# A change to a kernel

A Trainium2 kernel in raw Bass. Each change is traced through the code before it is run; then its result is given, and at the end why.

## The inputs

The reference program's inputs, by name, type and shape:

~~~text
x: float32 [4, 256, 256]
ctx_2048: float32 [4, 256, 256]
mask_Bx1xS2_ff0: float32 [4, 1, 256]
mask_1xSxS2_ff0: float32 [1, 256, 256]
g_xattn: float32 [4]
g_ffn: float32 [4]
L0_ffn_weight: float32 [256, 256]
L1_ffn_wg: float32 [32, 256]
L1_ffn_w1: float32 [32, 256, 96]
L1_ffn_v1: float32 [32, 256, 96]
L1_ffn_w2: float32 [32, 96, 256]
L2_xattn_Wq: float32 [256, 2048]
L2_xattn_bq: float32 [2048]
L2_xattn_Wk: float32 [256, 512]
L2_xattn_bk: float32 [512]
L2_xattn_Wv: float32 [256, 512]
L2_xattn_bv: float32 [512]
L2_xattn_Wo: float32 [2048, 256]
L2_xattn_qn_w: float32 [128]
L2_xattn_kn_w: float32 [128]
L2_ffn_router_logits: float32 [256, 8]
L2_ffn_gating_einsum: float32 [8, 2, 256, 256]
L2_ffn_linear: float32 [8, 256, 256]
L2_ffn_per_expert_scale: float32 [8]
L2_ffn_router_scale: float32 [256]
L3_xattn_ln_w: float32 [256]
L3_xattn_ln_b: float32 [256]
L3_xattn_wq: float32 [2048, 256]
L3_xattn_wq_scale: float32 []
L3_xattn_q_in_scale: float32 [256]
L3_xattn_wqx: float32 [2048, 256]
L3_xattn_wqx_scale: float32 []
L3_xattn_qx_in_scale: float32 [256]
L3_xattn_wk: float32 [1024, 256]
L3_xattn_wk_scale: float32 []
L3_xattn_k_in_scale: float32 [256]
L3_xattn_wv: float32 [1024, 256]
L3_xattn_wv_scale: float32 []
L3_xattn_v_in_scale: float32 [256]
L3_xattn_w_kv_x: float32 [2048, 256]
L3_xattn_qln_w: float32 [128]
L3_xattn_qln_b: float32 [128]
L3_xattn_kln_w: float32 [128]
L3_xattn_kln_b: float32 [128]
L3_xattn_qxln_w: float32 [128]
L3_xattn_qxln_b: float32 [128]
L3_xattn_kxln_w: float32 [128]
L3_xattn_kxln_b: float32 [128]
L3_xattn_wproj: float32 [256, 4096]
L3_xattn_proj_w_scale: float32 []
L3_xattn_proj_in_scale: float32 []
L3_xattn_proj_smooth: float32 [4096]
L3_ffn_wa: float32 [256, 16]
L3_ffn_rg: float32 [16, 256, 128]
L3_ffn_rgb: float32 [16, 128]
L3_ffn_rw1: float32 [16, 256, 128]
L3_ffn_rb1: float32 [16, 128]
L3_ffn_rw2: float32 [16, 128, 256]
L3_ffn_rb2: float32 [16, 256]
L3_ffn_sg: float32 [2, 256, 128]
L3_ffn_sgb: float32 [2, 128]
L3_ffn_sw1: float32 [2, 256, 128]
L3_ffn_sb1: float32 [2, 128]
L3_ffn_sw2: float32 [2, 128, 256]
L3_ffn_sb2: float32 [2, 256]
~~~

## The kernel

This version passes the check below. Parts that the changes do not touch are left out, as marked.

~~~python
import numpy as np
import concourse.bass as bass
import concourse.mybir as mybir
from contextlib import ExitStack
F32 = mybir.dt.float32
BF16 = mybir.dt.bfloat16
I32 = mybir.dt.int32
F32R = mybir.dt.float32r
U32 = mybir.dt.uint32
U16 = mybir.dt.uint16
ALU = mybir.AluOpType
ACT = mybir.ActivationFunctionType
AX = mybir.AxisListType
P = 128
B, S, D = 4, 256, 256
NT = B * S // P
KB = D // P
TB = S // P
NTOK = B * S
HALF = 512
# ... lines 21 to 25 left out
HEADS = 16
# ... lines 27 to 32 left out
COL, _at = {}, 0
for _name, _n in COLS:
    COL[_name] = (_at, _at + _n)
    _at += _n
NCOL = _at
class Steps:
    def __init__(self, eng, sem):
        self.eng, self.sem, self.base, self.k = eng, sem, 0, 0
    def mark(self, ins):
        ins.then_inc(self.sem, 1)
        self.k += 1
    def wait(self):
        self.eng.wait_ge(self.sem, self.base + self.k)
# ... lines 46 to 48 left out
    def leave(self, trips):
# ... lines 50 to 59 stand in the diff
        self.biased = kinds[0] == "rms"
        self.fp8 = not self.biased
        self.rounds, self.total = len(kinds), len(kinds) * HEADS
# ... lines 63 to 72 left out
        self.normed = [u for u in range(len(self.units)) if self.units[u][2] != "v"]
# ... lines 74 to 78 left out
        self.ring = 3 if self.biased else 2
        self.end = starts[-1] + HEADS + self.out_lag
    def loaded(self, u):
        _, b, what, _, _ = self.units[u]
# ... lines 83 to 88 left out
        _, b, what, j, n = self.units[u]
# ... lines 90 to 115 left out
    def projection(self, b, what, n):
        return max(i for i, u in enumerate(self.projected) if self.units[u][1:3] == (b, what) and
                   self.units[u][4] == n) + 1
# ... lines 119 to 125 stand in the diff
MID_CROSS = [(kb, n) for n in range(4) for kb in range(KB)]
# ... lines 127 to 134 left out
KV_LATE_AT = ((-5, -4, -3), (-5, -4, -4, -3, -3, -2))
# ... lines 136 to 141 stand in the diff
def build(nc, T, out, we_dram, kv_first, kv_cross):
    ctx = ExitStack()
    with ctx:
        def sb(name, shape, dt=F32, where=ctx):
            return where.enter_context(nc.sbuf_tensor(name, shape, dt))
        def sem(name):
            return ctx.enter_context(nc.semaphore(name))
        x_tok = sb("x_tok", [P, NT, D])
        h_feat = sb("h_feat", [P, KB, NTOK])
        c_feat = sb("c_feat", [P, KB, NTOK])
        ident = sb("ident", [P, P])
# ... lines 153 to 155 left out
        cols = sb("cols", [P, NCOL])
        rcols = sb("rcols", [P, NCOL])
        qcols = sb("qcols", [P, COL["smooth"][0]])
        gate = sb("gate", [P, 8])
# ... lines 160 to 162 left out
        iota_f = sb("iota_f", [P, 16])
# ... lines 164 to 170 left out
        wg1 = sb("wg1", [P, KB, 32])
# ... lines 172 to 177 stand in the diff
        with ExitStack() as a:
            wo_raw = sb("wo_raw", [P, HEADS, D], where=a)
        w_high, w_low = ({n: sb(f"w{n}_{part}", shape, F32R) for n, shape in wshapes} for part in ("high", "low"))
        with ExitStack() as a:
            h_tok = sb("h_tok", [P, NT, D], where=a)
# ... lines 183 to 221 left out
        with ExitStack() as a:
# ... lines 223 to 232 left out
            with ExitStack() as a2:
                we_t = sb("we_t", [18, NTOK], where=a2)
            sb("we_t_hold", [18, NTOK], where=a)
            h_hi = sb("h_hi", [P, KB, NTOK], F32R, where=a)
            h_lo = sb("h_lo", [P, KB, NTOK], F32R, where=a)
            w13_hi = [sb(f"w13_hi{i}", [P, KB * 2 * 256], F32R, where=a) for i in range(2)]
            w2_hi = [sb(f"w2_hi{i}", [P, 2, D], F32R, where=a) for i in range(2)]
            with ExitStack() as low:
                w13 = [sb(f"w13_{i}", [P, KB * 2 * 256], where=low) for i in range(2)]
                w2 = [sb(f"w2_{i}", [P, 2, D], where=low) for i in range(2)]
# ... lines 243 to 249 stand in the diff
            lgx = sb("lgx", [P, NT, 32], where=a)
            ex = sb("ex", [P, NT, 32], where=a)
# ... lines 252 to 257 left out
        with ExitStack() as a:
            sb("h_hold", [P, 6, D], where=a)
            h_late = sb("h_late", [P, NT, D], where=a)
        with ExitStack() as a:
# ... lines 262 to 287 left out
            usum = [sb(f"usum{i}", [P, 4], where=a) for i in range(2)]
            uve = [sb(f"uve{i}", [P, 4], where=a) for i in range(2)]
            urs = [sb(f"urs{i}", [P, 4], where=a) for i in range(2)]
            wmean = [sb(f"wmean{i}", [P, 4], where=a) for i in range(2)]
# ... lines 292 to 297 stand in the diff
        gate_ready = sem("gate_ready")
        dve_step, pool_step, act_step = sem("dve_step"), sem("pool_step"), sem("act_step")
        source_step_done, round_step_done = sem("source_step_done"), sem("round_step_done")
        ln_var, ln_rstd, h_ready = sem("ln_var"), sem("ln_rstd"), sem("h_ready")
        h_hi_ready, h_split = sem("h_hi_ready"), sem("h_split")
        turned, turned_out = sem("turned"), sem("turned_out")
        shift_ready, centred, into_ready, scaled_in = (sem("shift_ready"), sem("centred"), sem("into_ready"),
                                                       sem("scaled_in"))
        rounded, quantised, whole_rounded = sem("rounded"), sem("quantised"), sem("whole_rounded")
        part_turned, part_out, prod_ready, x_added = (sem("part_turned"), sem("part_out"), sem("prod_ready"),
# ... lines 308 to 312 left out
        kv_w_in = sem("kv_w_in")
        kv_ready, kv_copied, kv_stored = sem("kv_ready"), sem("kv_copied"), [sem(f"kv_stored{i}") for i in range(4)]
        keys_in, keys_mid = [sem(f"keys_in{i}") for i in range(3)], sem("keys_mid")
        first_hi = sem("first_hi")
        layer_done = sem("layer_done")
        out_done = sem("out_done")
# ... lines 319 to 330 stand in the diff
        lw = {k: sem(f"l3_{k}") for k in ("w_in", "w_mid", "w_hi", "w_lo", "wo_in", "wo_hi", "wo_lo")}
        for f in (L2X, L3X):
            at[f.name] = {k: sem(f"{f.name}_{k}") for k in
# ... lines 334 to 346 left out
        def row_view(ap):
            return ap.rearrange("b (j p) d -> p (b j) d", p=P)
        def spread(ap, shape):
            return ap.unsqueeze(2).to_broadcast(shape)
        def raw_unit(f, u):
            if f.loaded(u):
                return k_in[(f.loads.index(u) + (len(L2X.loads) if f.fp8 else 0)) % 3][:, :]
            return ps[f.bank(f.projected.index(u))][:, :]
        def run(steps):
            for _ in steps:
                pass
        block = ctx.enter_context(nc.Block())
        @block.sync
        def _(sp):
# ... lines 361 to 493 left out
            def cross_query(n):
                part = (slice(None), slice(None), slice(n * HALF, (n + 1) * HALF))
                sp.wait_ge(at["l3x"]["proj_ready"], L3X.projection(B - 1, "q", n))
# ... lines 497 to 502 stand in the diff
                query_bias(n)
# ... lines 504 to 506 left out
            sp.dma_start(wsets[1]["k"][:, :, :], T["l3s_k"]).then_inc(lw["w_in"], 16)
# ... lines 508 to 520 left out
            sp.wait_ge(at["l3x"]["proj_ready"], L3X.projection(B - 1, "v", 1))
            sp.dma_start(wo_raw[:, :, :], T["l3c_o"]).then_inc(lw["wo_in"], 16)
            for b in range(B, 2 * B):
                for i in range(4 * (b - B), 4 * (b - B) + 4):
                    if i == 4 * (b - B) + 2:
                        values_load_cross(b, 0)
# ... lines 527 to 536 stand in the diff
            st.mark(pool.memset(ident[:, :], 0.0))
            st.mark(pool.memset(ones_col[:, :], 1.0))
# ... lines 539 to 541 left out
            st.wait()
            pool.affine_select(out=ident[:, :], in_=ident[:, :], compare_op=ALU.not_equal, fill=1.0, base=0,
                               pattern=[[-1, P]], channel_multiplier=1).then_inc(const_ready, 1)
# ... lines 545 to 552 stand in the diff
                                       ALU.pow).then_inc(ln_rstd, 1)
            part_scales(4 * B)
            def ln_scale():
                for half in range(2):
                    tiles = slice(half * NT // 2, (half + 1) * NT // 2)
                    n_ln[0] += 1
                    pool.wait_ge(ln_var, n_ln[0])
                    pool.tensor_tensor(rstd[:, tiles], var_eps[:, tiles], neg_half[:, 0:NT // 2],
                                       ALU.pow).then_inc(ln_rstd, 1)
            def attention(f, fill=lambda t: None):
# ... lines 563 to 599 left out
                def first(i, slot):
                    pool.wait_ge(s[f"w13_in{slot}"], i * 16 + 16)
                    if apart and not (isinstance(i, int) and i == 0):
                        pool.wait_ge(s["gu_ready"], (i * 2 + slot - 1) * 2)
                    st.mark(pool.tensor_tensor(w13_hi[slot][:, 0:n13], w13[slot][:, raw13],
                                               ones_col[:, :].to_broadcast([P, n13]), ALU.mult))
                    st.wait()
                    pool.tensor_tensor(w13_lo[slot][:, 0:n13], w13[slot][:, raw13],
                                       w13_hi[slot][:, 0:n13].bitcast(F32), ALU.subtract).then_inc(s["w13_split"], 1)
# ... lines 609 to 637 left out
            def low_output(raw_o, part=slice(0, HEADS), n=1):
                pool.wait_ge(lw["wo_hi"], n)
                pool.tensor_tensor(w_low["o"][:, part, :], raw_o[:, part, :], w_high["o"][:, part, :].bitcast(F32),
                                   ALU.subtract).then_inc(lw["wo_lo"], 1)
            split_weights(L1F)
            part_scales(B)
            run(attention(L2X))
            ln_scale()
# ... lines 646 to 658 stand in the diff
            pe.wait_ge(const_ready, 4)
# ... lines 660 to 671 left out
            def turn(tok, ready, values):
                for half in range(2):
                    turn_half(tok, half, ready, values[half])
            def feat_ready():
                pe.wait_ge(turned_out, 4 * jobs[0])
# ... lines 677 to 819 left out
            def logits(w, E):
                for t in range(NT):
                    for kb in range(KB):
                        mm = pe.matmul(ps[4][:, t * E:(t + 1) * E], h_feat[:, kb, t * P:(t + 1) * P], w[:, kb, :],
                                       start=kb == 0, stop=kb == KB - 1)
                mm.then_inc(logits_ready, 1)
# ... lines 826 to 1056 left out
            packed_experts(L1F)
            run(attention(L2X, begin_late(FIRST_LN, h_tok)))
            turn(h_tok, h_ready, (1, 2))
# ... lines 1060 to 1085 stand in the diff
            st = Steps(act_e, act_step)
            jobs = [0]
            def copy_turned(feat, high=None):
                for c in range(4):
                    act_e.wait_ge(turned, 4 * jobs[0] + c + 1)
                    part = (slice(None), c % 2, slice((c // 2) * HALF, (c // 2 + 1) * HALF))
                    if high is not None:
                        act_e.activation(high[part], ps[c][:, :], ACT.Copy).then_inc(h_hi_ready, 1)
                    act_e.activation(feat[part], ps[c][:, :], ACT.Copy).then_inc(turned_out, 1)
                jobs[0] += 1
# ... lines 1096 to 1099 left out
            def centre_part(k, b, tok=h_tok):
                act_e.wait_ge(shift_ready, k * B + b + 1)
                for t in range(b * TB, (b + 1) * TB):
                    kw = {"scale": rstd[:, t:t + 1]} if k >= 2 else {}
                    ins = act_e.activation(tok[:, t, :], x_tok[:, t, :], ACT.Identity, bias=shift[:, t:t + 1], **kw)
                ins.then_inc(quantised if k >= 3 else centred, 1)
# ... lines 1106 to 1115 left out
            def part(feat, b):
                return feat[:, :, b * S:(b + 1) * S]
            def two(bank):
                return bank[:, :].rearrange("p (k s) -> p k s", k=KB)
# ... lines 1120 to 1280 left out
            def router(E, func, n_in):
                act_e.wait_ge(logit_sub, n_in)
                act_e.activation(ex[:, :, 0:E], lgx[:, :, 0:E], func).then_inc(exp_ready, 1)
# ... lines 1284 to 1336 left out
            def attention(f, fill=lambda t: None):
# ... lines 1338 to 1341 left out
                def square(u):
# ... lines 1343 to 1346 left out
                    elif f.fp8:
                        act_e.wait_ge(s["proj_ready"], f.projected.index(u) + 1)
                    else:
# ... lines 1350 to 1356 stand in the diff
                    p = f.projected.index(u)
# ... lines 1358 to 1360 left out
                    act_e.activation(v_tok[:, j, n * HALF:(n + 1) * HALF], ps[f.bank(p)][:, :],
                                     ACT.Copy).then_inc(s["v_out"], 1)
# ... lines 1363 to 1456 left out
            def high_cross(t):
                late_last(t)
                if t in HIGH_CROSS_AT:
                    n, kb = divmod(HIGH_CROSS_AT.index(t), KB)
                    here = slice(n * HALF, (n + 1) * HALF)
# ... lines 1462 to 1464 left out
                if t in OUT_CROSS_AT:
                    p = OUT_CROSS_AT.index(t)
                    act_e.wait_ge(at["l3x"]["out_ready"], (B - 1) * HEADS + 4 * p + 4)
                    if p == 0:
                        act_e.wait_ge(lw["wo_in"], 32)
# ... lines 1470 to 1482 stand in the diff
            ss, rs = Steps(v, source_step_done), Steps(v, round_step_done)
            def link(ins):
                st.mark(ins)
                st.wait()
            n_ln = [LAST_LN * B]
            def moments(src_tok, half):
                tiles = range(half * NT // 2, (half + 1) * NT // 2)
# ... lines 1490 to 1495 left out
            def variance(src_tok, half):
                moments(src_tok, half)
                tiles = slice(half * NT // 2, (half + 1) * NT // 2)
                v.tensor_scalar(var_eps[:, tiles], mv[:, tiles, 1], EPS, None, ALU.add).then_inc(ln_var, 1)
# ... lines 1500 to 1506 left out
            def layernorm(src_tok, begun=0):
                for half in range(begun, 2):
                    variance(src_tok, half)
                for half in range(2):
                    normalise_half(src_tok, half)
# ... lines 1512 to 1518 left out
            def tiles(b):
                return slice(b * TB, (b + 1) * TB)
# ... lines 1521 to 1524 left out
            def part_moments(k, b):
# ... lines 1526 to 1538 left out
                if k == LAST_LN:
                    ins = v.tensor_scalar(var_eps[:, tiles(b)], mv[:, tiles(b), 1], 1.0 + EPS, EPS * EPS, ALU.mult,
                                          ALU.add)
                else:
# ... lines 1543 to 1549 stand in the diff
                v.wait_ge(centred, k * B + b + 1)
                link(v.tensor_reduce(amax[:, 4 * b:4 * b + 4],
                                     h_tok[:, tiles(b), :].rearrange("p t (k f) -> p (t k) f", k=KB), AX.X, ALU.max,
                                     apply_absolute_value=True))
            def part_scale(k, b):
                here = slice(4 * b, 4 * b + 4)
# ... lines 1556 to 1729 left out
            def logits_in(n, E):
                v.wait_ge(logits_ready, n + 1)
                return ps[4][:, 0:NT * E].rearrange("p (t e) -> p t e", t=NT)
            def topk_weights(E, layer):
                shape = [P, NT, E]
                link(v.tensor_tensor(we[:, :, 0:E], ex[:, :, 0:E], msk[:, :, 0:E], ALU.mult))
                link(v.tensor_reduce(rsum[:, :], we[:, :, 0:E], AX.X, ALU.add))
                link(v.reciprocal(rrec[:, :], rsum[:, :]))
                link(v.tensor_scalar(rrec[:, :], rrec[:, :], gate[:, 4 + layer:5 + layer], None, ALU.mult))
                link(v.tensor_tensor(we[:, :, 0:E], we[:, :, 0:E], spread(rrec[:, :], shape), ALU.mult))
# ... lines 1740 to 1757 left out
            def split_h():
                for c in range(4):
                    splits[0] += 1
                    v.wait_ge(h_hi_ready, splits[0])
                    v.wait_ge(turned_out, split_base[0] + c + 1)
                    part = (slice(None), c % 2, slice((c // 2) * HALF, (c // 2 + 1) * HALF))
                    v.tensor_tensor(h_lo[part], h_feat[part], h_hi[part].bitcast(F32), ALU.subtract)\
                        .then_inc(h_split, 1)
            split_base = [0]
            def experts(f):
# ... lines 1768 to 1773 left out
                def combine(e, slot):
                    for n in range(f.units):
                        v.wait_ge(s["gated_ready"], e * f.units + n + 1)
                        g = gated[n % 2][0:f.F, :]
                        if f.biased:
                            ins = v.scalar_tensor_tensor(g, ps[2 + n % 2][0:f.F, :],
                                                         cols[:, bass.ds(e + COL["up_b"][0], 1)],
                                                         g, ALU.add, ALU.mult)
                        else:
                            ins = v.tensor_tensor(g, ps[2 + n % 2][0:f.F, :], g, ALU.mult)
# ... lines 1784 to 1787 left out
                def add(e, then=lambda c: None):
                    for c in range(4):
# ... lines 1790 to 1792 left out
                        for i in range(2):
                            t = 2 * c + i
                            ins = v.scalar_tensor_tensor(x_tok[:, t, :], ps[4 + c][:, i * D:(i + 1) * D],
# ... lines 1796 to 1899 left out
            def attention(f, gain, fill=lambda t: None):
                s = at[f.name]
                def source_step(b, i, step):
# ... lines 1903 to 1919 left out
                    elif step == 4:
                        ins = v.tensor_tensor(zc[:, :], zb[:, :], mb[:, :], ALU.add)
                    else:
                        if b:
                            v.wait_ge(s["proj_ready"], f.last_use(b - 1, i))
                        ins = v.tensor_tensor(src_e4[i][:, :, :].rearrange("p k s -> p (k s)"), zc[:, :],
# ... lines 1926 to 1942 left out
                def biased(u):
# ... lines 1944 to 1949 left out
                    if r >= f.ring:
                        v.wait_ge(s["turn_ready"], r - f.ring + 1)
                    if what == "q" and b == 0 and n:
                        v.wait_ge(par_in, 16 * 13)
                    bias = bias_q[:, 3 - n, :] if what == "q" else bias_k[:, :]
                    v.tensor_tensor(uraw[r % f.ring][:, :], raw_unit(f, u), bias, ALU.add).then_inc(s["raw_ready"], 1)
# ... lines 1956 to 1963 stand in the diff
                    r = f.unit(u)[4]
                    v.wait_ge(s["rs_ready"], r + 1)
                    shape = [P, 4, P]
                    dst = uraw[r % f.ring][:, :].rearrange("p (h d) -> p h d", h=4)
# ... lines 1968 to 2009 left out
                    v.sem_inc(s["y_added"], 1)
# ... lines 2011 to 2079 left out
            link(v.tensor_tensor(we[:, :, 0:8], we[:, :, 0:8],
                                 cols[:, a:a + 8].unsqueeze(1).to_broadcast([P, NT, 8]), ALU.mult))
            v.sem_inc(we_ready, 1)
            experts(L2F)
# ... lines 2084 to 2089 stand in the diff
                    kb, n = MID_CROSS[MID_CROSS_AT.index(t)]
                    v.wait_ge(lw["w_in"], 16 * (3 + n + 1))
                    centre(wsets[1]["q"], kb, n, lw["w_mid"])
                if t - 1 in HIGH_CROSS_AT:
                    p = HIGH_CROSS_AT.index(t - 1)
                    n, kb = divmod(p, KB)
                    part = (slice(None), kb, slice(n * HALF, (n + 1) * HALF))
                    v.wait_ge(lw["w_hi"], len(HIGH_SELF) + p + 1)
# ... lines 2098 to 2129 stand in the diff
    I = {k: np.asarray(a) for k, a in inputs.items()}
# ... lines 2131 to 2152 left out
        e, _, f = gate.shape
# ... lines 2154 to 2180 left out
    feeds, T = {}, {}
    for name, a in arrays.items():
        feeds["in_" + name] = np.ascontiguousarray(a)
        T[name] = nc.dram_tensor("in_" + name, a.shape, F32, kind="ExternalInput").ap()
# ... lines 2185 to 2190 left out
~~~

## The check

Each version is built for the chip and then run in the instruction-level simulator with its race detector on. The run must end, and the outputs must be finite and agree with the reference within bounds. A version can fail by a data race, a semaphore race, a deadlock, NaN or inf, wrong values, a read of memory that it has not written, or a refusal by the build. The simulator fills memory that was never written with NaN and refuses most reads of bytes that still belong to an earlier tile.

## Change 1, to the kernel above

~~~diff
--- before.py
+++ after.py
@@ -50,10 +50,16 @@
         assert self.k == self.per, (self.sem, self.k, self.per)
         self.base, self.k = self.outer + self.per * trips, 0
 class Ffn:
-    def __init__(self, name, layer, experts, width, blocks, func, biased):
+    def __init__(self, name, layer, experts, width, blocks, func, biased, before=(0, 0, 0)):
         self.name, self.layer, self.E, self.F, self.FB, self.func, self.biased = (
             name, layer, experts, width, blocks, func, biased)
         self.units = 2 * blocks
+        self.items = 2 * experts
+        self.i0, self.u0, self.y0 = before
+    def half(self, i):
+        return i // self.E
+    def y_bank(self, i):
+        return 6 - 2 * self.half(i)
 class Attn:
     def __init__(self, name, kv_heads, kinds, starts):
         self.name, self.KV, self.kinds, self.starts = name, kv_heads, kinds, starts
@@ -119,7 +125,7 @@
 EXPERTS1, WIDTH1 = 32, 96
 L1F = Ffn("l1f", 1, EXPERTS1 * WIDTH1 // P, P, 1, ACT.Silu, False)
 L2F = Ffn("l2f", 2, 8, 128, 2, ACT.Gelu_apprx_tanh, False)
-L3F = Ffn("l3f", 3, 18, 128, 1, ACT.Gelu, True)
+L3F = Ffn("l3f", 3, 18, 128, 1, ACT.Gelu, True, (8, 32, 32))
 L2X = Attn("l2x", 4, ("rms",) * B, (0, 16, 32, 48))
 L3X = Attn("l3x", 8, ("self",) * B + ("cross",) * B, (0, 16, 32, 48, 64, 80, 96, 112))
 MID_SELF = [("q", kb, n) for n in range(4) for kb in range(KB)] + [("k", kb, n) for n in range(2) for kb in range(KB)]
@@ -136,6 +142,8 @@
 KV_LATE_FIRST = (1, 2)
 FIRST_LN, LAST_LN = 4, 5
 OUT_CROSS_AT = (64, 68, 72, 76)
+NEAR_LN = 6
+AHEAD = 2
 HIGH_SELF = [("k", 0, slice(0, 1024)), ("k", 1, slice(0, 1024)), ("q", 0, slice(0, 1024)), ("q", 1, slice(0, 1024)),
              ("v", 0, slice(0, 1024)), ("v", 1, slice(0, 1024)), ("q", 0, slice(1024, 2048)),
              ("q", 1, slice(1024, 2048))]
@@ -172,6 +180,7 @@
         wg2 = sb("wg2", [P, KB, 8])
         wg3 = sb("wg3", [P, KB, 16])
         down_b = sb("down_b", [18, D])
+        we = sb("we", [P, NT, 32])
         wshapes = [("k", [P, KB, 1024]), ("v", [P, KB, 1024]), ("q", [P, KB, 2048]), ("o", [P, HEADS, D])]
         with ExitStack() as a:
             wsets = [{n: sb(f"w{n}{i}", shape, where=a) for n, shape in wshapes} for i in range(2)]
@@ -243,7 +252,6 @@
             w13_lo = [sb(f"w13_lo{i}", [P, KB * 2 * 256], F32R, where=a) for i in range(2)]
             w2_lo = [sb(f"w2_lo{i}", [P, 2, D], F32R, where=a) for i in range(2)]
             gated = [sb(f"gated_{i}", [P, HALF], where=a) for i in range(2)]
-            we = sb("we", [P, NT, 32], where=a)
         with ExitStack() as a:
             sb("act_hold", [P, 2, NTOK], where=a)
             lg = sb("lg", [P, NT, 32], where=a)
@@ -292,6 +300,35 @@
             nmax = [sb(f"nmax{i}", [P, 2], where=a) for i in range(3)]
             psums = [sb(f"psums{i}", [P, 2], where=a) for i in range(3)]
             prec = [sb(f"prec{i}", [P, 2], where=a) for i in range(3)]
+        def near(name, kb, shape, dt=F32):
+            with ExitStack() as a:
+                sb(f"{name}_hold", [P, kb * 256], where=a)
+                return sb(name, shape, dt, where=a)
+        last_sq = [near(f"last_sq{i}", 18 + 2 * i, [P, HALF]) for i in range(2)]
+        squares = {"l2x": sq, "l3x": last_sq}
+        h_near = near("h_near", 2, [P, NT, D])
+        near_hi = [near("near_hi0", 14, [P, KB, HALF], F32R), near("near_hi1", 62, [P, KB, HALF], F32R)]
+        near_lo = [near("near_lo0", 18, [P, KB, HALF], F32R), near("near_lo1", 10, [P, KB, HALF], F32R)]
+        near_gated = [near(f"near_gated{i}", 28 + 2 * i, [P, HALF]) for i in range(2)]
+        last_act_hi = [near(f"last_act_hi{i}", kb, [P, 1, HALF], F32R) for i, kb in enumerate((32, 34, 73))]
+        last_act_lo = [near(f"last_act_lo{i}", kb, [P, 1, HALF], F32R) for i, kb in enumerate((36, 38, 77))]
+        last_w13 = [near(f"last_w13_{i}", 83 + 2 * i, [P, KB * 2 * P]) for i in range(2)]
+        last_w13_hi = [near(f"last_w13_hi{i}", 87 + 2 * i, [P, KB * 2 * P], F32R) for i in range(2)]
+        last_w13_lo = [near(f"last_w13_lo{i}", 91 + 2 * i, [P, KB * 2 * P], F32R) for i in range(2)]
+        last_w2 = [near(f"last_w2_{i}", 22 + i, [P, 1, D]) for i in range(2)]
+        last_w2_hi = [near(f"last_w2_hi{i}", 95 + i, [P, 1, D], F32R) for i in range(2)]
+        last_w2_lo = [near(f"last_w2_lo{i}", 4 + i, [P, 1, D], F32R) for i in range(2)]
+        with ExitStack() as a:
+            sb("near_router_hold", [P, 68 * 256], where=a)
+            near_lgx = sb("near_lgx", [P, NT, 32], where=a)
+            near_ex = sb("near_ex", [P, NT, 32], where=a)
+            near_msk = sb("near_msk", [P, NT, 32], where=a)
+            near_top8 = sb("near_top8", [P, NT, 8], where=a)
+            near_idx8 = sb("near_idx8", [P, NT, 8], U32, where=a)
+            near_idxf = sb("near_idxf", [P, NT, 8], where=a)
+            near_sum = sb("near_sum", [P, NT], where=a)
+            near_rec = sb("near_rec", [P, NT], where=a)
+        near_we_t = near("near_we_t", 44, [18, NTOK])
         ps = [ctx.enter_context(nc.psum_tensor(f"ps{i}", [P, HALF], F32)) for i in range(8)]
         x_in, c_in, par_in = [sem("x_in0"), sem("x_in1")], sem("c_in"), sem("par_in")
         const_ready = sem("const_ready")
@@ -319,12 +356,15 @@
         logits_ready, logit_sub, exp_ready = sem("logits_ready"), sem("logit_sub"), sem("exp_ready")
         we_ready, we_turned, we_t_ready, bias_prod = (sem("we_ready"), sem("we_turned"),
                                                       sem("we_t_ready"), sem("bias_prod"))
+        near_hi_ready, near_split = sem("near_hi_ready"), sem("near_split")
+        bias_added = sem("bias_added")
         fs = {}
-        for f in (L1F, L2F, L3F):
+        for f in (L1F, L2F):
             fs[f.name] = {k: sem(f"{f.name}_{k}") for k in
                           ("w13_in0", "w13_in1", "w2_in0", "w2_in1", "w13_split", "w2_split", "gu_ready",
                            "gated_ready", "prod_done", "hi_ready", "act_ready",
                            "y_ready", "y_added")}
+        fs["l3f"] = {**fs["l2f"], "w13_hi": sem("l3f_w13_hi"), "w2_hi": sem("l3f_w2_hi")}
         at = {}
         fp8_only = ("src_ready", "sum_ready", "o_all", "v_out")
         rms_only = ("raw_ready", "w_in")
@@ -497,6 +537,28 @@
                 if n:
                     sp.wait_ge(lw["w_in"], 16 * (3 + n))
                 sp.dma_start(wsets[1]["q"][part], T["l3c_q"][part]).then_inc(lw["w_in"], 16)
+            def store_half(f, half):
+                sp.wait_ge(fs[f.name]["y_added"], f.y0 + (half + 1) * f.E * 2)
+                sp.dma_start(row_view(out[half * B // 2:(half + 1) * B // 2]),
+                             x_tok[:, half * NT // 2:(half + 1) * NT // 2, :]).then_inc(out_done, 16)
+            def last_weights(f):
+                s = fs[f.name]
+                def first(i):
+                    if i >= 2:
+                        sp.wait_ge(s["w13_split"], f.i0 + i - 1)
+                    sp.dma_start(last_w13[i % 2][:, :], T["l3f_w13"][i % f.E]).then_inc(s[f"w13_in{i % 2}"], 16)
+                def second(i):
+                    if i >= 2:
+                        sp.wait_ge(s["w2_split"], f.i0 + i - 1)
+                    sp.dma_start(last_w2[i % 2][:, :, :], T["l3f_w2"][i % f.E]).then_inc(s[f"w2_in{i % 2}"], 16)
+                sp.wait_ge(at["l3x"]["norm_ready"], len(L3X.normed))
+                for i in range(f.items + 2):
+                    if i < f.items:
+                        first(i)
+                    if i >= 2:
+                        second(i - 2)
+                    if i == f.E + 6:
+                        store_half(f, 0)
             packed_weights(L1F)
             sp.wait_ge(layer_done, 4)
             for n in range(1, 4):
@@ -527,10 +589,9 @@
                     if i >= 3:
                         key_load(L3X, i)
                 values_load_cross(b, 1)
-            expert_weights(L3F, layer_done, 7)
-            sp.wait_ge(layer_done, 9)
-            sp.dma_start(row_view(out), x_tok[:, :, :]).then_inc(out_done, 16)
-            sp.wait_ge(out_done, 16)
+            last_weights(L3F)
+            store_half(L3F, 1)
+            sp.wait_ge(out_done, 32)
         @block.gpsimd
         def _(pool):
             st = Steps(pool, pool_step)
@@ -545,8 +606,8 @@
             pool.wait_ge(const_ready, 4)
             n_ln = [0]
             def part_scales(count):
-                for n in range(count):
-                    here = slice(n % B * TB, (n % B + 1) * TB)
+                for _ in range(count):
+                    here = slice(n_ln[0] % B * TB, (n_ln[0] % B + 1) * TB)
                     n_ln[0] += 1
                     pool.wait_ge(ln_var, n_ln[0])
                     pool.tensor_tensor(rstd[:, here], var_eps[:, here], neg_half[:, 0:TB],
@@ -646,13 +707,37 @@
             ln_scale()
             split_weights(L2F, lambda: low_output(wsets[1]["o"]))
             part_scales(B)
+            def last_low_first(i):
+                s = fs["l3f"]
+                pool.wait_ge(s["w13_hi"], i + 1)
+                pool.tensor_tensor(last_w13_lo[i % 2][:, :], last_w13[i % 2][:, :],
+                                   last_w13_hi[i % 2][:, :].bitcast(F32), ALU.subtract).then_inc(s["w13_split"], 1)
+            def last_low_second(i):
+                s = fs["l3f"]
+                pool.wait_ge(s["w2_hi"], i + 1)
+                if i == 0:
+                    pool.wait_ge(part_turned, NEAR_LN * B + 2)
+                pool.tensor_tensor(last_w2_lo[i % 2][:, :, :], last_w2[i % 2][:, :, :],
+                                   last_w2_hi[i % 2][:, :, :].bitcast(F32), ALU.subtract).then_inc(s["w2_split"], 1)
             def low_cross(t):
                 if t - 1 in OUT_CROSS_AT:
                     p = OUT_CROSS_AT.index(t - 1)
                     low_output(wo_raw, slice(4 * p, 4 * p + 4), p + 2)
+                if t in (112, 113, 130):
+                    part_scales(1)
+                if t in (123, 125):
+                    last_low_first((t - 123) // 2)
+                if t in (124, 126):
+                    last_low_second((t - 124) // 2)
+                if t in (132, 136):
+                    last_low_first(2 + (t - 132) // 4)
             run(attention(L3X, low_cross))
-            ln_scale()
-            split_weights(L3F)
+            part_scales(1)
+            for i in range(2, L3F.items + 1):
+                if i + 2 < L3F.items:
+                    last_low_first(i + 2)
+                if 2 <= i - 1 < L3F.items:
+                    last_low_second(i - 1)
         @block.tensor
         def _(pe):
             jobs = [0]
@@ -1060,26 +1145,92 @@
             feat_ready()
             logits(wg2, 8)
             experts(L2F)
-            run(attention(L3X, begin_late(LAST_LN, h_late)))
-            turn(h_tok, h_ready, (3, 4))
-            feat_ready()
-            logits(wg3, 16)
-            experts(L3F)
-            for t in range(NT):
-                if t == 0:
-                    pe.wait_ge(layer_done, 8)
-                mm = pe.transpose(ps[t // 4][0:18, (t % 4) * P:(t % 4 + 1) * P], we[:, t, 0:18], ident[:, :])
-                if t % 4 == 3:
-                    mm.then_inc(we_turned, 1)
-            for t in range(NT):
-                if t % 4 == 0:
-                    pe.wait_ge(we_t_ready, t // 4 + 3)
-                if t % 2 == 0:
-                    pe.wait_ge(fs[L3F.name]["y_added"], L3F.E * 4 - 3 + t // 2)
-                mm = pe.matmul(ps[4 + t // 2][:, (t % 2) * D:(t % 2 + 1) * D], we_t[:, t * P:(t + 1) * P],
-                               down_b[:, :], start=True, stop=True)
-                if t % 2:
+            def last_gates(i):
+                f, s = L3F, fs["l3f"]
+                pe.wait_ge(near_split, 2 * f.half(i) + 2)
+                pe.wait_ge(s["w13_split"], f.i0 + i + 1)
+                if i >= 2:
+                    pe.wait_ge(s["prod_done"], f.u0 + i - 1)
+                whi, wlo = (w[i % 2][:, :].rearrange("p (k g f) -> p k g f", k=KB, g=2)
+                            for w in (last_w13_hi, last_w13_lo))
+                hi, lo = near_hi[f.half(i)], near_lo[f.half(i)]
+                for g in range(2):
+                    for kb in range(KB):
+                        for q, (w, h) in enumerate(((whi, hi), (whi, lo), (wlo, hi))):
+                            mm = pe.matmul(ps[2 * g + i % 2][:, :], w[:, kb, g, :], h[:, kb, :],
+                                           start=kb == 0 and q == 0, stop=kb == KB - 1 and q == 2)
+                mm.then_inc(s["gu_ready"], 1)
+            def last_down(i):
+                f, s = L3F, fs["l3f"]
+                pe.wait_ge(s["w2_split"], f.i0 + i + 1)
+                pe.wait_ge(s["act_ready"], f.u0 + i + 1)
+                if i == 0:
+                    pe.wait_ge(at["l3x"]["o_out"], L3X.total)
+                    pe.wait_ge(at["l3x"]["y_added"], L3X.rounds)
+                if i == f.E:
+                    pe.wait_ge(bias_added, 2)
+                for t in range(NT // 2):
+                    if t % 2 == 0 and i % f.E:
+                        pe.wait_ge(s["y_added"], f.y0 + 2 * (i - 1) + t // 2 + 1)
+                    for q, (a_, w) in enumerate(((last_act_hi, last_w2_hi), (last_act_hi, last_w2_lo),
+                                                 (last_act_lo, last_w2_hi))):
+                        mm = pe.matmul(ps[f.y_bank(i) + t // 2][:, (t % 2) * D:(t % 2 + 1) * D],
+                                       a_[i % 3][:, 0, t * P:(t + 1) * P], w[i % 2][:, 0, :],
+                                       start=q == 0, stop=q == 2)
+                    if t % 2:
+                        mm.then_inc(s["y_ready"], 1)
+            def near_logits(half, bank, w, E):
+                pe.wait_ge(part_out, NEAR_LN * B + 2 * half + 2)
+                for i in range(NT // 2):
+                    t = half * NT // 2 + i
+                    for kb in range(KB):
+                        mm = pe.matmul(bank[:, i * E:(i + 1) * E], h_feat[:, kb, t * P:(t + 1) * P], w[:, kb, :],
+                                       start=kb == 0, stop=kb == KB - 1)
+                mm.then_inc(logits_ready, 1)
+            last_late = begin_late(LAST_LN, h_late)
+            def toward_l3f(t):
+                last_late(t)
+                if t == 119:
+                    pe.wait_ge(at["l3x"]["norm_ready"], len(L3X.normed))
+                    for b in range(2):
+                        turn_part(NEAR_LN, b, h_near, quantised, (NEAR_LN - 1) * B + b + 1, ps[2 + b])
+                if t == 122:
+                    pe.wait_ge(at["l3x"]["turn_out"], len(L3X.normed))
+                    near_logits(0, ps[5], wg3, 16)
+                if t in (130, 134):
+                    last_gates((t - 130) // 4)
+            run(attention(L3X, toward_l3f))
+            def beside_l3f(i):
+                if i == 2:
+                    pe.wait_ge(at["l3x"]["pt_out"], L3X.total)
+                    turn_part(NEAR_LN, 2, h_near, quantised, (NEAR_LN - 1) * B + 3, ps[4])
+                elif i == 3:
+                    pe.wait_ge(logit_sub, 3)
+                    turn_part(NEAR_LN, 3, h_near, quantised, (NEAR_LN - 1) * B + 4, ps[5])
+                elif i == 5:
+                    near_logits(1, ps[4], wg3, 16)
+                elif i == 9:
+                    pe.wait_ge(we_ready, 4)
+                    for t in range(NT):
+                        mm = pe.transpose(ps[4 + t // 4][0:18, (t % 4) * P:(t % 4 + 1) * P], we[:, t, 0:18],
+                                          ident[:, :])
+                        if t % 4 == 3:
+                            mm.then_inc(we_turned, 1)
+                elif i in (11, 13):
+                    half = (i - 11) // 2
+                    pe.wait_ge(we_t_ready, 4)
+                    if half:
+                        pe.wait_ge(bias_added, 1)
+                    for t in range(NT // 2):
+                        mm = pe.matmul(ps[4 + t // 2][:, (t % 2) * D:(t % 2 + 1) * D],
+                                       near_we_t[:, (half * 4 + t) * P:(half * 4 + t + 1) * P], down_b[:, :],
+                                       start=True, stop=True)
                     mm.then_inc(bias_prod, 1)
+            for i in range(2, L3F.items + AHEAD):
+                if i < L3F.items:
+                    last_gates(i)
+                last_down(i - AHEAD)
+                beside_l3f(i)
         @block.scalar
         def _(sc_eng):
             act_e = sc_eng
@@ -1350,7 +1501,7 @@
                         act_e.wait_ge(s["raw_ready"], r + 1)
                     if r >= 2:
                         act_e.wait_ge(s["stat_ready"], r - 1)
-                    act_e.activation(sq[r % 2][:, :], raw_unit(f, u) if f.fp8 else uraw[r % f.ring][:, :],
+                    act_e.activation(squares[f.name][r % 2][:, :], raw_unit(f, u) if f.fp8 else uraw[r % f.ring][:, :],
                                      ACT.Square).then_inc(s["sq_ready"], 1)
                 def value(u):
                     b, _, j, n, _ = f.unit(u)
@@ -1470,13 +1621,80 @@
                     part = slice(4 * p, 4 * p + 4)
                     act_e.activation(w_high["o"][:, part, :], wo_raw[:, part, :], ACT.Copy)\
                         .then_inc(lw["wo_hi"], 1)
-            run(attention(L3X, high_cross))
-            copy_turned(h_feat, h_hi)
-            router(16, ACT.Sigmoid, 3)
-            experts(L3F)
-            for i in range(2):
-                act_e.wait_ge(we_turned, i + 3)
-                act_e.activation(we_t[:, i * HALF:(i + 1) * HALF], ps[i][0:18, :], ACT.Copy).then_inc(we_t_ready, 1)
+            def copy_near(b, bank):
+                act_e.wait_ge(part_turned, NEAR_LN * B + b + 1)
+                act_e.activation(part(near_hi[b // 2], b % 2), two(bank), ACT.Copy).then_inc(near_hi_ready, 1)
+                act_e.activation(part(h_feat, b), two(bank), ACT.Copy).then_inc(part_out, 1)
+            def last_high_first(i):
+                f, s = L3F, fs["l3f"]
+                act_e.wait_ge(s[f"w13_in{i % 2}"], 8 * f.i0 + 16 * (i // 2 + 1))
+                if i >= 2:
+                    act_e.wait_ge(s["gu_ready"], f.u0 + i - 1)
+                act_e.activation(last_w13_hi[i % 2][:, :], last_w13[i % 2][:, :], ACT.Copy)\
+                    .then_inc(s["w13_hi"], 1)
+            def last_high_second(i):
+                f, s = L3F, fs["l3f"]
+                act_e.wait_ge(s[f"w2_in{i % 2}"], 8 * f.i0 + 16 * (i // 2 + 1))
+                if i >= 2:
+                    act_e.wait_ge(s["y_ready"], f.y0 + 2 * (i - 1))
+                act_e.activation(last_w2_hi[i % 2][:, :, :], last_w2[i % 2][:, :, :], ACT.Copy)\
+                    .then_inc(s["w2_hi"], 1)
+            def last_gelu(i):
+                f, s, a = L3F, fs["l3f"], COL["gate_b"][0] + i % L3F.E
+                act_e.wait_ge(s["gu_ready"], f.u0 + i + 1)
+                if i >= 2:
+                    act_e.wait_ge(s["act_ready"], f.u0 + i - 1)
+                act_e.activation(near_gated[i % 2][:, :], ps[i % 2][:, :], ACT.Gelu, bias=cols[:, a:a + 1])\
+                    .then_inc(s["gated_ready"], 1)
+            def last_high(i):
+                f, s = L3F, fs["l3f"]
+                act_e.wait_ge(s["prod_done"], f.u0 + i + 1)
+                if i >= 3:
+                    act_e.wait_ge(s["y_ready"], f.y0 + 2 * (i - 2))
+                act_e.activation(last_act_hi[i % 3][:, 0, :], near_gated[i % 2][:, :], ACT.Copy)\
+                    .then_inc(s["hi_ready"], 1)
+            def near_router(half, func, n):
+                here = slice(half * NT // 2, (half + 1) * NT // 2)
+                act_e.wait_ge(logit_sub, n)
+                act_e.activation(near_ex[:, here, 0:16], near_lgx[:, here, 0:16], func).then_inc(exp_ready, 1)
+            def toward_l3f(t):
+                high_cross(t)
+                if t in (113, 114):
+                    centre_part(NEAR_LN, t - 113, h_near)
+                if t in (120, 121):
+                    copy_near(t - 120, ps[2 + t - 120])
+                if t in (122, 124):
+                    last_high_first((t - 122) // 2)
+                if t in (123, 125):
+                    last_high_second((t - 123) // 2)
+                if t == 128:
+                    near_router(0, ACT.Sigmoid, 3)
+                if t in (131, 135):
+                    last_gelu((t - 131) // 4)
+                    last_high_first(2 + (t - 131) // 4)
+                if t in (133, 137):
+                    last_high((t - 133) // 4)
+                if t == 134:
+                    centre_part(NEAR_LN, 2, h_near)
+            run(attention(L3X, toward_l3f))
+            centre_part(NEAR_LN, 3, h_near)
+            for i in range(2, L3F.items + 1):
+                if i == 6:
+                    near_router(1, ACT.Sigmoid, 4)
+                if i < L3F.items:
+                    last_gelu(i)
+                    if i + 2 < L3F.items:
+                        last_high_first(i + 2)
+                    last_high(i)
+                if i in (3, 4):
+                    copy_near(i - 1, ps[1 + i])
+                if 2 <= i - 1:
+                    last_high_second(i - 1)
+                if i == 10:
+                    for half in range(2):
+                        act_e.wait_ge(we_turned, half + 3)
+                        act_e.activation(near_we_t[:, half * HALF:(half + 1) * HALF], ps[4 + half][0:18, :],
+                                         ACT.Copy).then_inc(we_t_ready, 1)
         @block.vector
         def _(v):
             st = Steps(v, dve_step)
@@ -1543,7 +1761,7 @@
                     ins = v.tensor_scalar(var_eps[:, tiles(b)], mv[:, tiles(b), 1], EPS, None, ALU.add)
                 ins.then_inc(ln_var, 1)
             def part_shift(k, b):
-                v.wait_ge(ln_rstd, k * B + b + 1 + (4 if k == LAST_LN else 0))
+                v.wait_ge(ln_rstd, k * B + b + 1 + (4 if k >= LAST_LN else 0))
                 v.scalar_tensor_tensor(shift[:, tiles(b)], mv[:, tiles(b), 0], -1.0, rstd[:, tiles(b)], ALU.mult,
                                        ALU.mult).then_inc(shift_ready, 1)
             def part_amax(k, b):
@@ -1956,8 +2174,8 @@
                 def mean_square(u):
                     r = f.unit(u)[4]
                     v.wait_ge(s["sq_ready"], r + 1)
-                    link(v.tensor_reduce(usum[r % 2][:, :], sq[r % 2][:, :].rearrange("p (h d) -> p h d", h=4),
-                                         AX.X, ALU.add))
+                    squared = squares[f.name][r % 2][:, :].rearrange("p (h d) -> p h d", h=4)
+                    link(v.tensor_reduce(usum[r % 2][:, :], squared, AX.X, ALU.add))
                     v.tensor_scalar(uve[r % 2][:, :], usum[r % 2][:, :], 1.0 / P, 1e-6 if f.biased else EPS,
                                     ALU.mult, ALU.add).then_inc(s["stat_ready"], 1)
                 def normalise(u):
@@ -2084,6 +2302,94 @@
             v.sem_inc(layer_done, 1)
             part_moments(LAST_LN, 2)
             n_ln[0] += B
+            def residual(b):
+                v.wait_ge(quantised, (NEAR_LN - 1) * B + b + 1)
+                link(v.scalar_tensor_tensor(x_tok[:, tiles(b), :], h_near[:, tiles(b), :], gate[:, 7:8],
+                                            x_tok[:, tiles(b), :], ALU.mult, ALU.add))
+            def near_low(b):
+                v.wait_ge(near_hi_ready, b + 1)
+                v.wait_ge(part_out, NEAR_LN * B + b + 1)
+                cols_ = slice(b % 2 * S, (b % 2 + 1) * S)
+                v.tensor_tensor(near_lo[b // 2][:, :, cols_], h_feat[:, :, b * S:(b + 1) * S],
+                                near_hi[b // 2][:, :, cols_].bitcast(F32), ALU.subtract).then_inc(near_split, 1)
+            def half_tiles(half):
+                return slice(half * NT // 2, (half + 1) * NT // 2)
+            def near_logits(half, bank, n):
+                v.wait_ge(logits_ready, n)
+                link(v.tensor_copy(near_lgx[:, half_tiles(half), 0:16],
+                                   bank[:, 0:NT // 2 * 16].rearrange("p (t e) -> p t e", t=NT // 2)))
+                v.sem_inc(logit_sub, 1)
+            def near_top2(half, n):
+                here, E = half_tiles(half), 16
+                v.wait_ge(exp_ready, n)
+                for t in range(NT)[here]:
+                    ins = v.max(out=near_top8[:, t, :], in_=near_ex[:, t, 0:E])
+                link(ins)
+                for t in range(NT)[here]:
+                    ins = v.max_index(out=near_idx8[:, t, :], in_max=near_top8[:, t, :], in_values=near_ex[:, t, 0:E])
+                link(ins)
+                link(v.tensor_copy(near_idxf[:, here, :], near_idx8[:, here, :]))
+                shape = [P, NT // 2, E]
+                it = iota_f[:, 0:E].unsqueeze(1).to_broadcast(shape)
+                for q, dst in ((0, near_msk), (1, near_lgx)):
+                    link(v.tensor_tensor(dst[:, here, 0:E], it, near_idxf[:, here, q:q + 1].to_broadcast(shape),
+                                         ALU.is_equal))
+                link(v.tensor_tensor(near_msk[:, here, 0:E], near_msk[:, here, 0:E], near_lgx[:, here, 0:E], ALU.add))
+            def near_weights(half):
+                here, E = half_tiles(half), 16
+                shape = [P, NT // 2, E]
+                link(v.tensor_tensor(we[:, here, 0:E], near_ex[:, here, 0:E], near_msk[:, here, 0:E], ALU.mult))
+                link(v.tensor_reduce(near_sum[:, here], we[:, here, 0:E], AX.X, ALU.add))
+                link(v.reciprocal(near_rec[:, here], near_sum[:, here]))
+                link(v.tensor_scalar(near_rec[:, here], near_rec[:, here], gate[:, 7:8], None, ALU.mult))
+                link(v.tensor_tensor(we[:, here, 0:E], we[:, here, 0:E], spread(near_rec[:, here], shape), ALU.mult))
+                link(v.memset(we[:, here, 16:18], 0.0))
+                link(v.tensor_scalar(we[:, here, 16:18], we[:, here, 16:18], gate[:, 7:8], None, ALU.add))
+                v.sem_inc(we_ready, 1)
+            def last_prod(i):
+                f, s, a = L3F, fs["l3f"], COL["up_b"][0] + i % L3F.E
+                v.wait_ge(s["gated_ready"], f.u0 + i + 1)
+                g = near_gated[i % 2][:, :]
+                v.scalar_tensor_tensor(g, ps[2 + i % 2][:, :], cols[:, a:a + 1], g, ALU.add, ALU.mult)\
+                    .then_inc(s["prod_done"], 1)
+            def last_low(i):
+                f, s = L3F, fs["l3f"]
+                v.wait_ge(s["hi_ready"], f.u0 + i + 1)
+                v.tensor_tensor(last_act_lo[i % 3][:, 0, :], near_gated[i % 2][:, :],
+                                last_act_hi[i % 3][:, 0, :].bitcast(F32), ALU.subtract).then_inc(s["act_ready"], 1)
+            def last_add(i):
+                f, s = L3F, fs["l3f"]
+                for c in range(2):
+                    v.wait_ge(s["y_ready"], f.y0 + 2 * i + c + 1)
+                    if i % f.E:
+                        v.wait_ge(s["y_added"], f.y0 + 2 * (i - 1) + c + 1)
+                    for k in range(2):
+                        t = f.half(i) * NT // 2 + 2 * c + k
+                        ins = v.scalar_tensor_tensor(x_tok[:, t, :], ps[f.y_bank(i) + c][:, k * D:(k + 1) * D],
+                                                     we[:, t, i % f.E:i % f.E + 1], x_tok[:, t, :], ALU.mult, ALU.add)
+                    ins.then_inc(s["y_added"], 1)
+            def toward_l3f(t):
+                if t in (111, 112):
+                    part_moments(NEAR_LN, t - 111)
+                if t in (113, 114):
+                    part_shift(NEAR_LN, t - 113)
+                if t in (116, 117):
+                    residual(t - 116)
+                if t in (121, 122):
+                    near_low(t - 121)
+                if t == 123:
+                    near_logits(0, ps[5], 3)
+                if t == 129:
+                    part_moments(NEAR_LN, 2)
+                if t == 130:
+                    near_top2(0, 3)
+                if t == 131:
+                    part_shift(NEAR_LN, 2)
+                    near_weights(0)
+                if t in (132, 136):
+                    last_prod((t - 132) // 4)
+                if t == 134:
+                    last_low(0)
             def beside_l3x(t):
                 late_norms(LAST_LN, t)
                 if t in MID_CROSS_AT:
@@ -2098,32 +2404,45 @@
                     v.scalar_tensor_tensor(w_low["q"][part], wsets[1]["q"][part], in_scale[:, 6 + kb:7 + kb],
                                            w_high["q"][part].bitcast(F32), ALU.mult, ALU.subtract)\
                         .then_inc(lw["w_lo"], 1)
-                if t == L3X.starts[-1] + 14:
-                    variance(x_tok, 0)
+                toward_l3f(t)
             run(attention(L3X, coef[:, 0:1], beside_l3x))
             v.sem_inc(layer_done, 1)
-            layernorm(x_tok, 1)
-            v.wait_ge(h_ready, 4)
-            split_base[0] = 4
-            split_h()
-            link(v.tensor_copy(lgx[:, :, 0:16], logits_in(2, 16)))
-            v.sem_inc(logit_sub, 1)
-            v.wait_ge(exp_ready, 3)
-            top2_mask(ex, 16)
-            topk_weights(16, 3)
-            link(v.memset(we[:, :, 16:18], 0.0))
-            link(v.tensor_scalar(we[:, :, 16:18], we[:, :, 16:18], gate[:, 7:8], None, ALU.add))
-            v.sem_inc(we_ready, 1)
-            hx = h_tok[:, :, :]
-            link(v.scalar_tensor_tensor(x_tok[:, :, :], hx, gate[:, 7:8], x_tok[:, :, :], ALU.mult, ALU.add))
-            v.sem_inc(layer_done, 1)
-            experts(L3F)
-            for c in range(4):
-                v.wait_ge(bias_prod, c + 1)
-                xs = x_tok[:, 2 * c:2 * c + 2, :]
-                st.mark(v.tensor_tensor(xs, ps[4 + c][:, :].rearrange("p (t d) -> p t d", t=2), xs, ALU.add))
-            st.wait()
-            v.sem_inc(layer_done, 1)
+            part_moments(NEAR_LN, 3)
+            part_shift(NEAR_LN, 3)
+            def bias_add(half):
+                v.wait_ge(bias_prod, half + 1)
+                for c in range(2):
+                    t = half * NT // 2 + 2 * c
+                    xs = x_tok[:, t:t + 2, :]
+                    ins = v.tensor_tensor(xs, ps[4 + c][:, :].rearrange("p (t d) -> p t d", t=2), xs, ALU.add)
+                link(ins)
+                v.sem_inc(bias_added, 1)
+            def beside_l3f(i):
+                if i == 2:
+                    residual(2)
+                if i == 3:
+                    residual(3)
+                if i in (4, 5):
+                    near_low(i - 2)
+                if i == 6:
+                    near_logits(1, ps[4], 4)
+                if i == 7:
+                    near_top2(1, 4)
+                if i == 8:
+                    near_weights(1)
+                if i == 12:
+                    v.wait_ge(fs["l3f"]["y_added"], L3F.y0 + 2 * (i - AHEAD))
+                    bias_add(0)
+                if i == 14:
+                    bias_add(1)
+            for i in range(2, L3F.items + AHEAD + 1):
+                if i - 1 < L3F.items:
+                    last_low(i - 1)
+                if i > AHEAD:
+                    last_add(i - AHEAD - 1)
+                if i < L3F.items:
+                    last_prod(i)
+                beside_l3f(i)
 def kernel(**inputs):
     import concourse.bacc as _bacc
     from concourse.bass_utils import run_bass_kernel_spmd as _run
~~~

### Trace

**Step 1, the hunks.**
- `Ffn` gets `before`, `items` (36 for L3F), `i0, u0, y0` = (8, 32, 32), `half` and `y_bank` (6, then 4).
- `NEAR_LN = 6` and `AHEAD = 2` are added; `we` moves to the outer level.
- The `near` buffers are overlays at KB offsets. `squares` picks `sq` or `last_sq`.
- `fs["l3f"]` shares L2F's semaphores, plus `w13_hi` and `w2_hi`. `near_hi_ready`, `near_split` and `bias_added` are new.
- SP: `last_weights`, `store_half`.
- Pool: `part_scales` counts from `n_ln`, then `last_low_first` and `last_low_second`.
- PE: `last_gates` (banks 0-3), `last_down` (6-7, then 4-5), `near_logits`, turns, bias products.
- ACT: `last_gelu`, `last_high`, `near_router`, `copy_near`.
- DVE: `last_prod`, `last_low`, `last_add`, `near_*`, `bias_add`.

**Step 2, bases of shared semaphores.** L2F has 8 experts and `units = 2 * blocks` = 4. `combine` waits `gated_ready` at `e * f.units + n + 1`, and the last such wait is 7·4+3+1 = 32, equal to `u0`. `y_ready` and `y_added` run over four chunks per expert, giving 32 = `y0`. Each weight slot takes 4 loads, 64, equal to `8 * f.i0`. L2F's incrementing lines are mostly left out, but the printed waits agree with these bases.

**Step 3, the gate banks and `near_gated`.** Can `last_gates(2)` overwrite bank 0 or 2 too soon? It waits for `prod_done` 32+1, so `last_prod(0)` has read bank 2. That product waited for `last_gelu(0)`, which read bank 0. `last_gelu(2)` waits `act_ready` 33, so `last_low(0)` has finished with `near_gated[0]`. At i=35 the same waits are 66, for item 33. This reuse is ordered.

**Step 4, the activation ring of three.** `last_high(3)` waits `y_ready` 32+2, both chunks of item 0, before rewriting slot 0. `last_low(3)` follows through `hi_ready` 36. A middle trip, i=18, waits 64, which is items 0 to 15. Slot 0 is free then.

**Step 5, the output banks.** `last_down(1)` waits `y_added` 33 before bank 6 and 34 before bank 7. At i=18 the banks become 4 and 5, and `pe.wait_ge(bias_added, 2)` protects them. `bias_add(0)` at DVE i=12 waits `y_added` 32+20; `last_add(9)` at that trip has just brought the count there. The next addition, `last_add(10)`, comes after the `link`. At item 35, `last_add` reads columns `we[:, t, 17:18]`, written by the linked `near_weights(1)`.

**Step 6, weight splitting.** SP `first(2)` waits `w13_split` 9, item 0's split. Pool's split waits `w13_hi`, so both readers of `last_w13[0]` are finished. ACT `last_high_first(2)` waits `gu_ready` 33 before replacing the high half, and Pool inherits that. For w2, `last_high_second(2)` waits `y_ready` 34. These lines close the reuse of both slots.

**Step 7, routing for half 0.** PE issues `near_logits` at t=122 and DVE copies at t=123, raising `logit_sub` to 3. ACT waits for 3 at t=128, and DVE's `near_top2(0, 3)` is at t=130. The old `router(16, ACT.Sigmoid, 3)` fixes two earlier increments, so half 0 brings the third. The producer precedes any mutual dependence here.

**Step 8, the turns for half 1.** PE i=2 turns part 2 into bank 4 after `pt_out` and `quantised`; i=3 turns part 3 into bank 5 after `logit_sub` 3. ACT copies them at i=3 and i=4. PE i=5 runs `near_logits(1, ps[4], wg3, 16)` after `part_out` 28. Bank 4 was read by `copy_near(2)` before that count. The logits therefore become available on PE; the copy to SBUF still has to happen.

**Step 9, routing for half 1 on ACT and DVE.** Does each queue reach its part without needing the other's later part? ACT trip 6 begins:
`if i == 6: near_router(1, ACT.Sigmoid, 4)`, whose first instruction is `act_e.wait_ge(logit_sub, n)`, n = 4. Only afterwards come `last_gelu(6)`, `last_high_first(8)` and `last_high(6)`.

DVE trip 6 runs, in order, `last_low(5)`, `last_add(3)`, `last_prod(6)`, and then `beside_l3f(6)`, where `near_logits(1, ps[4], 4)` ends with `v.sem_inc(logit_sub, 1)`. That is the increment to 4.

`last_prod(6)` waits `gated_ready` at 32+7 = 39. ACT's gelu calls before trip 6 are items 0 and 1 inside attention (t=131, 135) and 2, 3, 4, 5 in the loop. That leaves the count at 32+6 = 38. The 39th increment belongs to `last_gelu(6)`, queued behind the router's wait.

So ACT waits for `logit_sub` 4, held behind DVE's wait for `gated_ready` 39, held behind ACT's wait. Each engine has its own in-order instruction stream; the Trainium skill's PSUM page calls the ScalarE and VectorE queues strict FIFO. Nothing can jump either wait.

**Step 10, can another increment break the cycle?** `logit_sub` is raised in the new code only by DVE `near_logits`, once at t=123 and once at trip 6. An extra earlier increment would have made the old third router wait pass before its logits were copied, so the base of two stands. `gated_ready` in L3F comes only from `last_gelu`. An extra L2F increment is not shown, and 32 matches the printed waits. Neither count has slack.

**Step 11, is trip 6 reached?** DVE's `last_low(5)` needs `last_high(5)`, from ACT trip 5. `last_add(3)` needs `last_down(3)` from PE trip 5, with its w2 high half prepared at ACT trip 4. PE `last_gates(6)` needs `prod_done` 37 and `w13_split` 15; `last_high_first(6)` ran at ACT trip 4. All are satisfied before the stop. Then PE stalls later, at gates for item 8, for want of `prod_done` 39.

**Step 12, remaining places.** `near_weights(1)` at DVE i=8, the PE transpose at i=9 and the ACT copy at i=10 would be in a workable order. The bias products follow `we_t_ready` 4. The overlay offsets depend on buffers whose declarations are partly left out, so their aliasing cannot be closed. `quantised` at 20 plus b+1 also rests on left-out increments.

**Step 13, forecast.** The certain fault on every schedule is the ACT/DVE cycle at trip 6: the router's wait stands ahead of `last_gelu(6)`, while the copy it needs stands behind `last_prod(6)`. An unseen overlay race could be met earlier, but no printed line shows one. The expected failure is a deadlock.

Verdict before the run: it deadlocks (chance of passing: 3 in 100).

### Result

The version deadlocked.

~~~text
DeadlockException: Deadlock detected!
simulate(): machine quiescent with 20 timeline(s) still parked — deadlock:
  core 0 I-13499: parked on SemWait { wait: SyncWait { sync_type: semaphore, id: 157, ant_name: Some("logit_sub"), wait_mode: sem_ge_imm, wait_value: Some(4), wait_reg: None }, receive_overhead_ns: 8 }
  core 0 I-17925: parked on SemWait { wait: SyncWait { sync_type: semaphore, id: 186, ant_name: Some("l2f_gated_ready"), wait_mode: sem_ge_imm, wait_value: Some(39), wait_reg: None }, receive_overhead_ns: 7 }
  core 0 I-2095: parked on SemWait { wait: SyncWait { sync_type: semaphore, id: 192, ant_name: Some("l3f_w13_hi"), wait_mode: sem_ge_imm, wait_value: Some(9), wait_reg: None }, receive_overhead_ns: 35 }
[cut]
~~~

## Trying a fix

Step 9 found this fault: ACT I-13499 is parked on logit_sub 4, DVE I-17925 on l2f_gated_ready 39, and Pool I-2095 on l3f_w13_hi 9 behind ACT; the rest is cut. Moving ACT's router to trip 7 lets last_gelu(6) run first.

~~~diff
--- before.py
+++ after.py
@@ -1680,5 +1680,5 @@
             centre_part(NEAR_LN, 3, h_near)
             for i in range(2, L3F.items + 1):
-                if i == 6:
+                if i == 7:
                     near_router(1, ACT.Sigmoid, 4)
                 if i < L3F.items:
~~~

ACT trip 6 now raises gated_ready to 39, so last_prod(6) and the logits copy run and logit_sub reaches 4. At trip 7 the router comes before DVE's near_top2(1, 4), and last_gelu(7) follows for last_prod(7). No count or space changes. The remaining risk is a race in the overlays, such as last_w2_lo over h_near, or a later fault that the stop hid; the later printed waits close. Chance of passing: 77 in 100.

The patched version passed the check.

The pass confirms that the routing order was the fault and that no later one stops the check; the patched version was not run on a chip. The patch cures the cycle: ACT's router moves one trip later, still ahead of `near_top2(1, 4)` at DVE trip 7. No wait is added and the change's overlap stays. The printed code shows no other place with this slip.

## Why change 1 failed

The deciding rule is that a wait must not stand in an engine's queue ahead of an increment that the wait's own producer needs first. It rests on the in-order queues that step 9 takes from the Trainium skill's PSUM page, so a chip would hang too (not run). Before the change, the router on ACT and the logits copy on DVE both stood wholly before `experts(L3F)`, so no expert product came between them.

The trace in hindsight. The forecast was right, and step 9 decided it with the two counts that the run reported. Step 11 is false where it says that PE stalls "at gates for item 8, for want of `prod_done` 39". PE stops a trip earlier, at trip 7 in `last_down(5)`, which waits for `w2_split` at 8+5+1 = 14. The count is 13, because `last_high_second(5)` stands behind the router at ACT trip 6 and Pool is parked before `last_low_second(5)`.

Steps 2, 10 and 12 rested on left-out increments. The runs bear out the bases of `logit_sub` and `gated_ready`. The patched version's pass shows no fault from the overlays or `quantised` in the simulator; it settles nothing about the chip.

To carry over. When software-pipelined work is spread over several engines' loops, write out each engine's queue for the trip where a side task is inserted, and check that no wait stands ahead of an increment that the wait's own producer needs first.
